# A change to a kernel

A Trainium2 kernel in Tile for eight cores. Each change is traced through the code before it is run; then its result is given, and at the end why.

## The inputs

From the reference program:

~~~python
kernel_name = 'mk_prb_d1_jaxref_r8_7a5701'
~~~

The reference program's inputs, by name, type and shape, before any split over the cores:

~~~text
L0_attn_x: bfloat16 [16, 512, 128]
L0_attn_Wqkv: bfloat16 [128, 384]
L0_attn_bqkv: bfloat16 [384]
L0_attn_Wout: bfloat16 [128, 128]
L0_attn_bout: bfloat16 [128]
L0_ffn_router_w1: bfloat16 [128, 128]
L0_ffn_router_w2: bfloat16 [128, 16]
L0_ffn_w1: bfloat16 [16, 128, 256]
L0_ffn_w2: bfloat16 [16, 128, 256]
L0_ffn_w3: bfloat16 [16, 256, 128]
~~~

## The kernel

This version passes the check below. Lines that stand in the diff are not repeated here, as marked.

~~~python
from contextlib import ExitStack
import ml_dtypes
import numpy as np
import concourse.bass as bass
from concourse import mybir
BF = mybir.dt.bfloat16
F32 = mybir.dt.float32
F16 = mybir.dt.float16
U32 = mybir.dt.uint32
ACT = mybir.ActivationFunctionType
ALU = mybir.AluOpType
AX = mybir.AxisListType
PSUM = bass.MemoryType.PSUM
def input_shard_spec():
    return {"L0_attn_x": (("core_a", "core_b", "hbm"), None, None)}
def _rope_table():
    theta = 10000.0 ** (-np.arange(0, 8, 2, dtype=np.float32) / 8)
# ... lines 18 to 24 stand in the diff
    wqkv, bqkv = ins["L0_attn_Wqkv"], ins["L0_attn_bqkv"]
    wout, bout = ins["L0_attn_Wout"], ins["L0_attn_bout"]
    rw1, rw2 = ins["L0_ffn_router_w1"], ins["L0_ffn_router_w2"]
    w1, w2, w3 = ins["L0_ffn_w1"], ins["L0_ffn_w2"], ins["L0_ffn_w3"]
    d_rope = nc.inline_tensor(_rope_table(), name="rope")
    d_id32 = nc.inline_tensor(np.eye(128, dtype=np.float32), name="id32")
    d_id16 = nc.inline_tensor(np.eye(128).astype(ml_dtypes.bfloat16), name="id16")
    d_iotap = nc.inline_tensor(
        (np.arange(128)[:, None] + 128 * np.arange(4)[None, :]).astype(np.float32), name="iotap")
    d_top = nc.dram_tensor("top_scratch", [2, 64, 32], F32)
    d_iota = nc.inline_tensor(
        np.broadcast_to(np.arange(512), (128, 512)).astype(np.float16).copy(), name="iota")
    with ExitStack() as es:
# ... lines 38 to 71 stand in the diff
        for q in range(2):
            s = slice(8 * q, 8 * q + 8)
            nc.sync.dma_start(out=w1_sb[:, s, :], in_=w1[s, :, :].rearrange("e d f -> d e f"))
# ... lines 75 to 88 stand in the diff
        def pads(b):
            nc.gpsimd.memset(qaug[b][:, :, :, 24:32], 0.0)
# ... lines 91 to 137 stand in the diff
        xh = [const.tile([128, 512], BF, name=f"xh{b}") for b in range(2)]
# ... lines 139 to 163 stand in the diff
        def st_b(b, t):
            pq = pq_of[b, t]
            tr = work.tile([128, 2, 16, 8], F32, name="trope", tag="trope")
# ... lines 167 to 192 stand in the diff
                    aug[:, t, 4 * hg:4 * hg + 4, :].rearrange("p n s -> p (n s)"), id16[:])
            d = dst[:, :, 128 * t:128 * t + 128]
            if b == 0 and which == 0:
                nc.vector.tensor_copy(d, pt[:])
# ... lines 197 to 253 stand in the diff
            rl = work.tile([128, 2, 4, 1], F32, name="rl", tag="rl")
            nc.vector.reciprocal(rl[:], po[:, :, :, 8:9])
            nc.vector.tensor_tensor(
                attn[b][:, 2 * qh:2 * qh + 2, 32 * hg:32 * hg + 32].rearrange(
                    "p i (g d) -> p i g d", d=8),
                po[:, :, :, 0:8], rl[:].to_broadcast([128, 2, 4, 8]), ALU.mult)
        NEG = -3.0e38
        logits = const.tile([64, 512], F32, name="logits")
        top = const.tile([64, 2, 32], F32, name="top")
        sinfo = const.tile([128, 2, 8], F32, name="sinfo")
        irow = const.tile([128, 2, 512], F32, name="irow")
        sel = const.tile([128, 8, 512], BF, name="sel")
        selT = const.tile([128, 8, 512], BF, name="selT")
        xgT = const.tile([128, 2, 16, 32], BF, name="xgT")
# ... lines 268 to 286 stand in the diff
            nc.scalar.copy(logits[:], pl[:])
        idx = const.tile([64, 32], U32, name="idx")
        tv = const.tile([64, 32], F32, name="tv")
        nm = const.tile([64, 1], F32, name="nm")
        z = const.tile([64, 2], F32, name="z")
        ev = const.tile([64, 32], F32, name="ev")
        cur = {0: logits}
        def topk(r, part):
            s = slice(8 * r, 8 * r + 8)
            if part == 0:
                nc.vector.max(tv[:, s], cur[r][:])
                if r == 0:
                    nc.vector.tensor_scalar(nm[:], tv[:, 0:1], -1.0, None, ALU.mult)
                    junk = work.tile([64, 512], BF, name="junk", tag="junk")
                    nc.scalar.activation(junk[:], logits[:], ACT.Exp, bias=nm[:],
                                         accum_out=z[:, 0:1])
            elif part == 1:
                nc.vector.max_index(idx[:, s], tv[:, s], cur[r][:])
            else:
                cur[r + 1] = work.tile([64, 512], F32, name="lg", tag="lg")
# ... lines 307 to 345 stand in the diff
                        nc.tensor.matmul(
                            pg[:, wi, e, c, :].rearrange("p (b s) -> p b s", b=2),
# ... lines 348 to 391 stand in the diff
                st_a(0, t)
            if 1 <= t < 5:
                st_b(0, t - 1)
                st_c(0, t - 1)
# ... lines 396 to 405 stand in the diff
        LAG = 3
# ... lines 407 to 467 stand in the diff
~~~

## The check

Each version is built for the chip and then run in the instruction-level simulator with its race detector on. The run must end, and the outputs must be finite and agree with the reference within bounds. A version can fail by a data race, a semaphore race, a deadlock, NaN or inf, wrong values, a read of memory that it has not written, or a refusal by the build. The simulator fills memory that was never written with NaN and refuses most reads of bytes that still belong to an earlier tile. Tile gives a tile its slot at its first write; tiles of one tag take their slots in the order in which the code first writes them, while other ready work may be reordered; a deadlock over slots is found when the kernel is built.

## Change 1, to the kernel above

~~~diff
--- before.py
+++ after.py
@@ -18,7 +18,7 @@
     freqs = np.arange(512, dtype=np.float32)[:, None] * theta[None, :]
     emb = np.concatenate([np.sin(freqs), np.cos(freqs)], axis=-1)
     both = np.stack([emb / np.sqrt(8.0), emb], axis=1).astype(np.float32)
-    return np.ascontiguousarray(both.reshape(4, 128, 2, 8).transpose(1, 0, 2, 3))
+    return np.ascontiguousarray(both.reshape(128, 4, 2, 8))
 def kernel(tc, ins, outs):
     nc = tc.nc
     x, out = ins["L0_attn_x"], outs[0]
@@ -38,34 +38,37 @@
         const = es.enter_context(tc.tile_pool(name="const", bufs=1))
         work = es.enter_context(tc.tile_pool(name="work", bufs=2))
         ps_s = es.enter_context(tc.tile_pool(name="ps_s", bufs=2, space=PSUM))
-        ps_t = es.enter_context(tc.tile_pool(name="ps_t", bufs=2, space=PSUM))
-        ps_m = es.enter_context(tc.tile_pool(name="ps_m", bufs=2, space=PSUM))
+        ps_t = es.enter_context(tc.tile_pool(name="ps_t", bufs=3, space=PSUM))
+        ps_v = es.enter_context(tc.tile_pool(name="ps_v", bufs=1, space=PSUM))
+        man = es.enter_context(tc.manual_schedule(engines={
+            mybir.EngineType.PE, mybir.EngineType.Activation, mybir.EngineType.DVE,
+            mybir.EngineType.Pool}))
         x_sb = const.tile([128, 8, 128], BF, name="x_sb")
-        xr = x[:, :, :].rearrange("b (t p) d -> p b t d", p=128)
-        for b in range(2):
-            nc.sync.dma_start(out=x_sb[:, 4 * b:4 * b + 4, :], in_=xr[:, b])
-        wq_sb = const.tile([128, 384], BF, name="wq_sb")
-        nc.scalar.dma_start(out=wq_sb[:], in_=wqkv[:, :])
-        bq_sb = const.tile([1, 384], BF, name="bq_sb")
-        nc.scalar.dma_start(out=bq_sb[:], in_=bqkv[:].unsqueeze(0))
+        xr = x[:, :, :].rearrange("b (p t) d -> p b t d", t=4)
+        w_hi = const.tile([128, 384], BF, name="w_hi")
+        bias = const.tile([128, 384], BF, name="bias")
         rope = const.tile([128, 4, 2, 8], F32, name="rope_sb")
+        id32 = const.tile([128, 128], F32, name="id32_sb")
+        id16 = const.tile([128, 128], BF, name="id16_sb")
+        nc.sync.dma_start(out=x_sb[:, 0:4, :], in_=xr[:, 0])
+        nc.scalar.dma_start(out=w_hi[:], in_=wqkv[:, :])
+        nc.scalar.dma_start(out=bias[0:1, :], in_=bqkv[:].unsqueeze(0))
+        nc.sync.dma_start(out=id32[:], in_=d_id32[:, :])
         nc.scalar.dma_start(out=rope[:], in_=d_rope[:, :, :, :])
-        id32 = const.tile([128, 128], F32, name="id32_sb")
-        nc.sync.dma_start(out=id32[:], in_=d_id32[:, :])
-        id16 = const.tile([128, 128], BF, name="id16_sb")
         nc.sync.dma_start(out=id16[:], in_=d_id16[:, :])
-        iota = const.tile([128, 512], F16, name="iota_sb")
-        nc.sync.dma_start(out=iota[:], in_=d_iota[:, :])
+        nc.sync.dma_start(out=x_sb[:, 4:8, :], in_=xr[:, 1])
+        rw1_b = const.tile([128, 128], BF, name="rw1_b")
+        nc.sync.dma_start(out=rw1_b[:], in_=rw1[:, :])
+        rw2_b = const.tile([128, 16], BF, name="rw2_b")
+        nc.sync.dma_start(out=rw2_b[:], in_=rw2[:, :])
         iotap = const.tile([128, 4], F32, name="iotap_sb")
         nc.sync.dma_start(out=iotap[:], in_=d_iotap[:, :])
         wo_sb = const.tile([128, 128], BF, name="wo_sb")
         nc.sync.dma_start(out=wo_sb[:], in_=wout[:, :])
         bo_sb = const.tile([128, 128], BF, name="bo_sb")
         nc.sync.dma_start(out=bo_sb[:], in_=bout[:].partition_broadcast(128))
-        rw1_b = const.tile([128, 128], BF, name="rw1_b")
-        nc.sync.dma_start(out=rw1_b[:], in_=rw1[:, :])
-        rw2_b = const.tile([128, 16], BF, name="rw2_b")
-        nc.sync.dma_start(out=rw2_b[:], in_=rw2[:, :])
+        iota = const.tile([128, 512], F16, name="iota_sb")
+        nc.sync.dma_start(out=iota[:], in_=d_iota[:, :])
         w1_sb = const.tile([128, 16, 256], BF, name="w1_sb")
         w2_sb = const.tile([128, 16, 256], BF, name="w2_sb")
         w3_sb = const.tile([128, 16, 2, 128], BF, name="w3_sb")
@@ -75,14 +78,13 @@
             nc.sync.dma_start(out=w2_sb[:, s, :], in_=w2[s, :, :].rearrange("e d f -> d e f"))
             nc.sync.dma_start(out=w3_sb[:, s, :, :],
                               in_=w3[s, :, :].rearrange("e (c f) d -> f e c d", f=128))
-        eps = const.tile([128, 1], F32, name="eps")
-        nc.vector.memset(eps[:], 1e-5)
+        warm = const.tile([128, 512], BF, name="warm")
+        nc.vector.memset(warm[:], 0.0)
         ones = const.tile([128, 128], BF, name="ones")
         nc.vector.memset(ones[:], 1.0)
-        warm = const.tile([128, 512], BF, name="warm")
-        nc.vector.memset(warm[:], 0.0)
-        bias = const.tile([128, 384], BF, name="bias")
-        nc.gpsimd.memset(bias[:], 0.0)
+        nc.vector.memset(bias[32:33, :], 0.0)
+        dumA = const.tile([128, 1], F32, name="dumA")
+        nc.scalar.activation(dumA[:], ones[:, 0:1], ACT.Exp)
         qaug = [const.tile([128, 4, 16, 32], BF, name=f"qaug{b}") for b in range(2)]
         kaug = [const.tile([128, 4, 16, 32], BF, name=f"kaug{b}") for b in range(2)]
         vaug = [const.tile([128, 4, 16, 32], BF, name=f"vaug{b}") for b in range(2)]
@@ -91,47 +93,33 @@
             nc.gpsimd.memset(kaug[b][:, :, :, 24:32], 1.0)
             nc.gpsimd.memset(vaug[b][:, :, :, 8:32], 1.0)
         pads(0)
-        man = es.enter_context(tc.manual_schedule(engines={
-            mybir.EngineType.PE, mybir.EngineType.Activation, mybir.EngineType.DVE}))
-        for _ in range(18):
-            pw = ps_m.tile([128, 512], F32, name="p_w", tag="m")
-            nc.tensor.matmul(pw[:, 0:384], lhsT=ones[:], rhs=warm[:, 0:384], start=True, stop=True)
-        w_hi = const.tile([128, 384], BF, name="w_hi")
-        w_lo = const.tile([128, 256], BF, name="w_lo")
-        w_eff = const.tile([128, 256], F32, name="w_eff")
-        b_eff = const.tile([1, 256], F32, name="b_eff")
-        b_lo = const.tile([1, 256], BF, name="b_lo")
-        def rotfold(src, dst):
+        for _ in range(14):
+            pw = ps_t.tile([128, 512], F32, name="p_w", tag="t")
+            nc.tensor.matmul(pw[:, 0:384], lhsT=warm[:, 0:128], rhs=warm[:, 0:384],
+                             start=True, stop=True)
+        w_rot = const.tile([128, 256], BF, name="w_rot")
+        def rotate(src, dst):
             s3 = src[:, 0:256].rearrange("p (h d) -> p h d", d=8)
-            d3 = dst[:].rearrange("p (h d) -> p h d", d=8)
-            nc.gpsimd.tensor_sub(d3[:, :, 0:4], s3[:, :, 0:4], s3[:, :, 1::2])
-            nc.gpsimd.tensor_add(d3[:, :, 4:8], s3[:, :, 4:8], s3[:, :, 0::2])
-        rotfold(wq_sb, w_eff)
-        rotfold(bq_sb, b_eff)
-        nc.gpsimd.tensor_copy(w_hi[:, 0:256], w_eff[:])
-        nc.gpsimd.tensor_copy(w_hi[:, 256:384], wq_sb[:, 256:384])
-        nc.gpsimd.tensor_sub(w_lo[:], w_eff[:], w_hi[:, 0:256])
-        nc.gpsimd.tensor_copy(bias[0:1, 0:256], b_eff[:])
-        nc.gpsimd.tensor_copy(bias[0:1, 256:384], bq_sb[:, 256:384])
-        nc.gpsimd.tensor_sub(b_lo[:], b_eff[:], bias[0:1, 0:256])
-        nc.gpsimd.tensor_copy(bias[32:33, 0:256], b_lo[:])
+            d3 = dst[:, 0:256].rearrange("p (h d) -> p h d", d=8)
+            nc.gpsimd.tensor_scalar(d3[:, :, 0:4], s3[:, :, 1::2], -1.0, None, ALU.mult)
+            nc.gpsimd.tensor_copy(d3[:, :, 4:8], s3[:, :, 0::2])
+        rotate(w_hi, w_rot)
+        rotate(bias[0:1, :], bias[32:33, :])
+        bias2 = bias
         stats = const.tile([128, 8, 6], F32, name="stats")
         mv = const.tile([128, 8, 2], F32, name="mv")
-        std = const.tile([128, 8], F32, name="std")
         rstd = const.tile([128, 8], F32, name="rstd")
         xn = const.tile([128, 8, 128], F32, name="xn")
         xnb = const.tile([128, 8, 128], BF, name="xnb")
         xres = const.tile([128, 8, 128], F32, name="xres")
         def ln_stats(b):
+            s = slice(4 * b, 4 * b + 4)
             for t in range(4 * b, 4 * b + 4):
                 nc.vector.bn_stats(stats[:, t, :], x_sb[:, t, :])
             for t in range(4 * b, 4 * b + 4):
                 nc.vector.bn_aggr(mv[:, t, :], stats[:, t, :])
-            s = slice(4 * b, 4 * b + 4)
-            nc.scalar.activation(std[:, s], mv[:, s, 1], ACT.Sqrt, bias=eps[:])
+            nc.gpsimd.tensor_scalar(rstd[:, s], mv[:, s, 1], 1e-5, -0.5, ALU.add, ALU.pow)
         def ln_apply(b, eng):
-            s = slice(4 * b, 4 * b + 4)
-            nc.vector.reciprocal(rstd[:, s], std[:, s])
             for t in range(4 * b, 4 * b + 4):
                 eng.tensor_scalar(xn[:, t, :], x_sb[:, t, :], mv[:, t, 0:1],
                                   rstd[:, t:t + 1], ALU.subtract, ALU.mult)
@@ -139,25 +127,39 @@
         xl = [const.tile([128, 512], BF, name=f"xl{b}") for b in range(2)]
         qT = [const.tile([128, 4, 512], BF, name=f"qT{b}") for b in range(2)]
         kT = [const.tile([128, 4, 512], BF, name=f"kT{b}") for b in range(2)]
-        pool_ps = {0: (ps_t, "t"), 1: (ps_m, "m")}
+        def tps(name, shape=(128, 512), dt=F32):
+            return ps_t.tile(list(shape), dt, name=name, tag="t")
+        def sps(name):
+            return ps_s.tile([128, 2, 512], F32, name=name, tag="s")
         def xpose_x(b):
-            p = ps_m.tile([128, 512], F32, name="p_xnT", tag="m")
-            for t in range(4):
-                nc.tensor.transpose(p[:, 128 * t:128 * t + 128], xn[:, 4 * b + t, :], id32[:])
-            for u in range(2):
-                s = slice(256 * u, 256 * u + 256)
-                nc.scalar.copy(xh[b][:, s], p[:, s])
-                nc.vector.tensor_tensor(xl[b][:, s], p[:, s], xh[b][:, s], ALU.subtract)
+            if b == 0:
+                pp = sps("p_xnT")
+                for u in range(2):
+                    p = pp[:, u, 0:256]
+                    for t in range(2):
+                        nc.tensor.transpose(p[:, 128 * t:128 * t + 128], xn[:, 2 * u + t, :], id32[:])
+                    s = slice(256 * u, 256 * u + 256)
+                    nc.scalar.copy(xh[b][:, s], p)
+                    nc.vector.tensor_tensor(xl[b][:, s], p, xh[b][:, s], ALU.subtract)
+            else:
+                p = tps("p_xnT")
+                for t in range(4):
+                    nc.tensor.transpose(p[:, 128 * t:128 * t + 128], xn[:, 4 + t, :], id32[:])
+                xf = work.tile([128, 512], F32, name="xf", tag="xf")
+                nc.scalar.copy(xh[b][:], p[:])
+                nc.scalar.copy(xf[:], p[:])
+                nc.gpsimd.tensor_sub(xl[b][:], xf[:], xh[b][:])
         pq_of, tr_of = {}, {}
         def st_a(b, t):
-            if b == 0:
-                pq = ps_s.tile([128, 2, 512], F32, name="p_qkv", tag="s")[:, 0, 0:384]
-            else:
-                pq = ps_m.tile([128, 512], F32, name="p_qkv", tag="m")[:, 0:384]
+            pq = sps("p_qkv")[:, 0, 0:384]
             ts = slice(128 * t, 128 * t + 128)
-            nc.tensor.matmul(pq, lhsT=ones[:], rhs=bias[:], start=True, stop=False)
+            nc.tensor.matmul(pq, lhsT=ones[0:1, :], rhs=bias[0:1, :], start=True, stop=False)
             nc.tensor.matmul(pq, lhsT=xh[b][:, ts], rhs=w_hi[:], start=False, stop=False)
-            nc.tensor.matmul(pq[:, 0:256], lhsT=xh[b][:, ts], rhs=w_lo[:], start=False, stop=False,
+            nc.tensor.matmul(pq[:, 0:256], lhsT=ones[32:33, :], rhs=bias[32:33, 0:256], start=False,
+                             stop=False, skip_group_check=True)
+            nc.tensor.matmul(pq[:, 0:256], lhsT=xh[b][:, ts], rhs=w_rot[:], start=False, stop=False,
+                             skip_group_check=True)
+            nc.tensor.matmul(pq[:, 0:256], lhsT=xl[b][:, ts], rhs=w_rot[:], start=False, stop=False,
                              skip_group_check=True)
             nc.tensor.matmul(pq, lhsT=xl[b][:, ts], rhs=w_hi[:], start=False, stop=True)
             pq_of[b, t] = pq
@@ -167,26 +169,30 @@
             nc.vector.tensor_tensor(
                 tr[:], pq[:, 0:256].rearrange("p (q h d) -> p q h d", q=2, d=8),
                 rope[:, t, :, :].unsqueeze(2).to_broadcast([128, 2, 16, 8]), ALU.mult)
-            nc.scalar.copy(vaug[b][:, t, :, 0:8],
-                           pq[:, 256:384].rearrange("p (h d) -> p h d", d=8))
+            vs = pq[:, 256:384].rearrange("p (h d) -> p h d", d=8)
+            if b == 0:
+                nc.scalar.copy(vaug[b][:, t, :, 0:8], vs)
+            else:
+                nc.vector.tensor_copy(vaug[b][:, t, :, 0:8], vs)
             tr_of[b, t] = tr
         def st_c(b, t):
             tr = tr_of[b, t]
             qa, ka = qaug[b][:, t], kaug[b][:, t]
-            nc.scalar.copy(qa[:, :, 0:16].rearrange("p n (r d) -> p n r d", d=8),
-                           tr[:, 0].unsqueeze(2).to_broadcast([128, 16, 2, 8]))
+            qd = qa[:, :, 0:16].rearrange("p n (r d) -> p n r d", d=8)
+            qs = tr[:, 0].unsqueeze(2).to_broadcast([128, 16, 2, 8])
             kd = ka[:, :, 0:32].rearrange("p n (r d) -> p n r d", d=16)[:, :, :, 0:8]
             ks = tr[:, 1].unsqueeze(2).to_broadcast([128, 16, 2, 8])
             if b == 0:
                 nc.vector.tensor_copy(kd, ks)
+                nc.scalar.copy(qd, qs)
             else:
-                nc.scalar.copy(kd, ks)
+                nc.gpsimd.tensor_copy(kd, ks)
+                nc.gpsimd.tensor_copy(qd, qs)
             nc.gpsimd.tensor_sub(ka[:, :, 8:16], tr[:, 1], ka[:, :, 0:8])
             nc.gpsimd.tensor_sub(qa[:, :, 16:24], tr[:, 0], qa[:, :, 0:8])
         def st_d(b, t, which):
-            pool, tag = pool_ps[b]
             aug, dst = ((kaug[b], kT[b]), (qaug[b], qT[b]))[which]
-            pt = pool.tile([128, 4, 128], BF, name="p_tr", tag=tag)
+            pt = tps("p_tr", (128, 4, 128), BF)
             for hg in range(4):
                 nc.tensor.transpose(
                     pt[:, hg, :],
@@ -197,57 +203,53 @@
             else:
                 nc.scalar.copy(d, pt[:])
         blocks = [(b, qh, hg) for b in range(2) for qh in range(2) for hg in range(4)]
-        ngm_of, pT_of, pv_of, oT_of = {}, {}, {}, {}
+        pT_of, pv_of, oT_of, qm_of = {}, {}, {}, {}
         def smax(k, i, gp):
             b, qh, hg = blocks[k]
-            if (i, gp) == (0, 0):
-                ngm_of[k] = work.tile([128, 2, 4], BF, name="ngm", tag="ngm")
             qs = 256 * qh + 128 * i
-            ps = ps_s.tile([128, 2, 512], F32, name="p_s", tag="s")
+            ps = sps("p_s")
             for j in range(2):
                 r = slice(64 * gp + 32 * j, 64 * gp + 32 * j + 24)
                 nc.tensor.matmul(ps[:, j, :], lhsT=qT[b][r, hg, qs:qs + 128],
                                  rhs=kT[b][r, hg, :], start=True, stop=True)
-            nc.vector.tensor_reduce(ngm_of[k][:, i, 2 * gp:2 * gp + 2], ps[:], AX.X, ALU.max,
+            h0 = 4 * hg + 2 * gp
+            nc.vector.tensor_reduce(qaug[b][:, 2 * qh + i, h0:h0 + 2, 24], ps[:], AX.X, ALU.max,
                                     negate=True)
-        def mrows(k):
+        def qmax(k):
             b, qh, hg = blocks[k]
-            pm = ps_m.tile([4, 256], BF, name="p_m", tag="m")
+            pm = tps("p_m", (128, 256), BF)
             for i in range(2):
-                nc.tensor.transpose(pm[:, 128 * i:128 * i + 128], ngm_of[k][:, i, :], id16[:])
-            mrow = work.tile([4, 256], BF, name="mrow", tag="mrow")
-            nc.scalar.copy(mrow[:], pm[:])
-            for g in range(4):
-                nc.sync.dma_start(
-                    out=qT[b][32 * g + 24:32 * g + 25, hg, 256 * qh:256 * qh + 256],
-                    in_=mrow[g:g + 1, :])
+                nc.tensor.transpose(
+                    pm[:, 128 * i:128 * i + 128],
+                    qaug[b][:, 2 * qh + i, 4 * hg:4 * hg + 4, :].rearrange("p n s -> p (n s)"), id16[:])
+            qm_of[k] = work.tile([128, 256], BF, name="qm", tag="qm")
+            nc.scalar.copy(qm_of[k][:], pm[:])
         attn = [const.tile([128, 4, 128], BF, name=f"attn{b}") for b in range(2)]
         def expo(k, kk, g):
             b, qh, hg = blocks[k]
             if (kk, g) == (0, 0):
                 pT_of[k] = work.tile([128, 4, 4, 256], BF, name="pT", tag="pT")
             r = slice(32 * g, 32 * g + 25)
-            st = ps_t.tile([128, 2, 256], F32, name="p_st", tag="t")
+            st = tps("p_st", (128, 2, 256))
             for j in range(2):
                 kt = 2 * kk + j
                 nc.tensor.matmul(st[:, j, :], lhsT=kT[b][r, hg, 128 * kt:128 * kt + 128],
-                                 rhs=qT[b][r, hg, 256 * qh:256 * qh + 256], start=True, stop=True)
+                                 rhs=qm_of[k][r, :], start=True, stop=True)
             nc.scalar.activation(pT_of[k][:, g, 2 * kk:2 * kk + 2, :], st[:], ACT.Exp)
-        def pvmm(k):
+        def pvmm(k, kt):
             b, qh, hg = blocks[k]
-            pv = ps_m.tile([128, 256], F32, name="p_pv", tag="m")
-            pv_of[k] = pv
-            for kt in range(4):
-                for g in range(4):
-                    nc.tensor.matmul(pv[32 * g:32 * g + 32, :],
-                                     lhsT=vaug[b][:, kt, 4 * hg + g, :],
-                                     rhs=pT_of[k][:, g, kt, :], start=kt == 0, stop=kt == 3)
-        def oevac(k):
-            oT_of[k] = work.tile([128, 256], F32, name="oT", tag="oT")
-            nc.scalar.copy(oT_of[k][:], pv_of[k][:])
+            if kt == 0:
+                pv_of[k] = ps_v.tile([128, 256], F32, name="p_pv", tag="v")
+            for g in range(4):
+                nc.tensor.matmul(pv_of[k][32 * g:32 * g + 32, :],
+                                 lhsT=vaug[b][:, kt, 4 * hg + g, :],
+                                 rhs=pT_of[k][:, g, kt, :], start=kt == 0, stop=kt == 3)
+            if kt == 3:
+                oT_of[k] = work.tile([128, 256], F32, name="oT", tag="oT")
+                nc.scalar.copy(oT_of[k][:], pv_of[k][:])
         def onorm(k):
             b, qh, hg = blocks[k]
-            po = ps_m.tile([128, 2, 4, 32], F32, name="p_o", tag="m")
+            po = sps("p_o")[:, 0, 0:256].rearrange("p (i g s) -> p i g s", i=2, g=4)
             for i in range(2):
                 nc.tensor.transpose(po[:, i].rearrange("p g s -> p (g s)"),
                                     oT_of[k][:, 128 * i:128 * i + 128], id32[:])
@@ -268,19 +270,20 @@
         eo = const.tile([128, 8, 128], BF, name="eo")
         hT = const.tile([128, 16, 2, 2, 32], BF, name="hT")
         rw2_f = const.tile([128, 32], F32, name="rw2_f")
-        nc.gpsimd.memset(rw2_f[:], 0.0)
-        nc.gpsimd.tensor_scalar(rw2_f[:, 0:16], rw2_b[:], 0.5, 0.0, ALU.mult, ALU.add)
         hid = {}
         def router1(b):
-            ph = ps_m.tile([128, 512], F32, name="p_h", tag="m")
+            ph = tps("p_h")
             nc.tensor.matmul(ph[:], lhsT=rw1_b[:], rhs=xh[b][:], start=True, stop=False)
             nc.tensor.matmul(ph[:], lhsT=rw1_b[:], rhs=xl[b][:], start=False, stop=True)
             th = work.tile([128, 512], F32, name="th", tag="th")
             nc.scalar.activation(th[:], ph[:], ACT.Tanh, scale=0.5)
+            hf = work.tile([128, 512], F32, name="xf", tag="xf")
+            nc.scalar.copy(hf[:], ph[:])
             hid[b] = work.tile([128, 512], F32, name="hid", tag="hid")
-            nc.vector.scalar_tensor_tensor(hid[b][:], th[:], 1.0, ph[:], ALU.add, ALU.mult)
+            nc.gpsimd.tensor_mul(th[:], th[:], hf[:])
+            nc.gpsimd.tensor_add(hid[b][:], th[:], hf[:])
         def router2():
-            pl = ps_m.tile([64, 512], F32, name="p_l", tag="m")
+            pl = tps("p_l", (64, 512))
             for b in range(2):
                 nc.tensor.matmul(pl[32 * b:32 * b + 32, :], lhsT=rw2_f[:], rhs=hid[b][:],
                                  start=True, stop=True)
@@ -307,39 +310,39 @@
                 nc.vector.match_replace(cur[r + 1][:], tv[:, s], cur[r][:], NEG)
         def topw():
             nc.scalar.activation(ev[:], tv[:], ACT.Exp, bias=nm[:], accum_out=z[:, 1:2])
+            nc.gpsimd.tensor_copy(top[:, 0, :], idx[:])
+        def topw2():
             den = work.tile([64, 2], F32, name="den", tag="den")
             nc.vector.scalar_tensor_tensor(den[:, 0:1], z[:, 0:1], 1e-9, z[:, 1:2],
                                            ALU.mult, ALU.add)
             nc.vector.reciprocal(den[:, 1:2], den[:, 0:1])
-            nc.gpsimd.tensor_copy(top[:, 0, :], idx[:])
             nc.vector.tensor_scalar(top[:, 1, :], ev[:], den[:, 1:2], 0.5, ALU.mult, ALU.mult)
             nc.sync.dma_start(out=d_top[:, :, :].rearrange("c p s -> p c s"), in_=top[:])
             for b in range(2):
                 nc.sync.dma_start(
                     out=irow[:, b, :],
                     in_=d_top[0, 32 * b:32 * b + 16, :].flatten().partition_broadcast(128))
+            for b in range(2):
                 for c in range(2):
                     nc.sync.dma_start(
                         out=sinfo[:, c, 4 * b:4 * b + 4],
                         in_=d_top[c, 32 * b:32 * b + 16, :].flatten().rearrange("(j p) -> p j", p=128),
                         allow_slow_non_contiguous=True)
-        def onehots():
-            for b in range(2):
-                for t in range(4):
-                    nc.gpsimd.tensor_scalar(selT[:, 4 * b + t, :], irow[:, b, :],
-                                            iotap[:, t:t + 1], None, ALU.is_equal)
-            for j in range(8):
-                nc.gpsimd.tensor_scalar(sel[:, j, :], iota[:], sinfo[:, 0, j:j + 1], None,
-                                        ALU.is_equal)
+        def mk_selT(b):
+            for t in range(4):
+                nc.gpsimd.tensor_scalar(selT[:, 4 * b + t, :], irow[:, b, :],
+                                        iotap[:, t:t + 1], None, ALU.is_equal)
+        def mk_sel(j):
+            nc.gpsimd.tensor_scalar(sel[:, j, :], iota[:], sinfo[:, 0, j:j + 1], None,
+                                    ALU.is_equal)
         def dispatch(b):
-            px = ps_m.tile([128, 512], F32, name="p_xg", tag="m")
+            px = tps("p_xg")
             for t in range(4):
                 nc.tensor.matmul(px[:], lhsT=xnb[:, 4 * b + t, :], rhs=selT[:, 4 * b + t, :],
                                  start=t == 0, stop=t == 3)
             nc.scalar.copy(xgT[:, b].rearrange("p e s -> p (e s)"), px[:])
-        pg_of, th_of = {}, {}
         def ffn_in(e2):
-            pg = ps_m.tile([128, 2, 2, 2, 64], F32, name="p_g", tag="m")
+            pg = tps("p_g", (128, 2, 2, 2, 64))
             for e in range(2):
                 for c in range(2):
                     for wi, w in enumerate((w1_sb, w2_sb)):
@@ -348,44 +351,63 @@
                             lhsT=w[:, 2 * e2 + e, 128 * c:128 * c + 128],
                             rhs=xgT[:, :, 2 * e2 + e, :], start=True, stop=True)
             th = work.tile([128, 256], F32, name="fth", tag="fth")
-            gate = pg[:, 0].rearrange("p e c n -> p (e c n)")
-            val = pg[:, 1].rearrange("p e c n -> p (e c n)")
-            nc.scalar.activation(th[:], gate, ACT.Tanh, scale=0.5)
-            u = work.tile([128, 256], F32, name="fu", tag="fu")
-            nc.vector.scalar_tensor_tensor(u[:], th[:], 1.0, gate, ALU.add, ALU.mult)
-            nc.vector.tensor_tensor(
-                hT[:, 2 * e2:2 * e2 + 2].rearrange("p e c b s -> p (e c b s)"), u[:], val, ALU.mult)
-        def ffn_out(j):
-            b, e4 = j // 4, j % 4
-            pe = ps_m.tile([128, 128], F32, name="p_eo", tag="m")
-            for c in range(2):
-                for el in range(4):
-                    e = 4 * e4 + el
-                    nc.tensor.matmul(pe[32 * el:32 * el + 32, :], lhsT=hT[:, e, c, b, :],
-                                     rhs=w3_sb[:, e, c, :], start=c == 0, stop=c == 1)
-            nc.scalar.activation(eo[:, j, :], pe[:], ACT.Copy, scale=sinfo[:, 1, j:j + 1])
-        y = const.tile([128, 8, 128], BF, name="y")
-        aT_of = {}
-        def final_a(b, qh):
-            pa = ps_m.tile([128, 256], BF, name="p_at", tag="m")
+            nc.scalar.activation(th[:], pg[:, 0].rearrange("p e c n -> p (e c n)"), ACT.Tanh, scale=0.5)
+            gv = work.tile([128, 2, 256], F32, name="fgv", tag="fgv")
+            nc.scalar.copy(gv[:], pg[:].rearrange("p w e c n -> p w (e c n)"))
+            m = work.tile([128, 2, 256], F32, name="fm", tag="fm")
+            nc.gpsimd.tensor_mul(m[:, 0], gv[:, 0], gv[:, 1])
+            nc.gpsimd.tensor_mul(m[:, 1], m[:, 0], th[:])
+            nc.gpsimd.tensor_add(hT[:, 2 * e2:2 * e2 + 2].rearrange("p e c b s -> p (e c b s)"),
+                                 m[:, 0], m[:, 1])
+        def ffn_out(j0):
+            pe = tps("p_eo", (128, 2, 128))
+            for jj in range(2):
+                b, e4 = (j0 + jj) // 4, (j0 + jj) % 4
+                for c in range(2):
+                    for el in range(4):
+                        e = 4 * e4 + el
+                        nc.tensor.matmul(pe[32 * el:32 * el + 32, jj, :], lhsT=hT[:, e, c, b, :],
+                                         rhs=w3_sb[:, e, c, :], start=c == 0, stop=c == 1)
+            for jj in range(2):
+                j = j0 + jj
+                nc.scalar.activation(eo[:, j, :], pe[:, jj], ACT.Copy, scale=sinfo[:, 1, j:j + 1])
+        units = [(b, qh) for b in range(2) for qh in range(2)]
+        y = {u: const.tile([128, 256], BF, name=f"y{u[0]}{u[1]}") for u in units}
+        every = {u: const.tile([128, 8, 256], BF, name=f"every{u[0]}{u[1]}") for u in units}
+        aT_of, cc_of = {}, {}
+        def open_cc():
+            cc_of[0] = es.enter_context(tc.collective(
+                replica_groups=[list(range(8))], shared_outs=[every[u][:] for u in units], sems=4))
+        def final_a(u):
+            b, qh = u
+            pa = tps("p_at", (128, 256), BF)
             for i in range(2):
                 nc.tensor.transpose(pa[:, 128 * i:128 * i + 128], attn[b][:, 2 * qh + i, :], id16[:])
-            aT_of[b, qh] = work.tile([128, 256], BF, name="aT", tag="aT")
-            nc.scalar.copy(aT_of[b, qh][:], pa[:])
-        def final_b(b, qh):
-            pf = ps_m.tile([128, 2, 128], F32, name="p_f", tag="m")
+            aT_of[u] = work.tile([128, 256], BF, name="aT", tag="aT")
+            nc.scalar.copy(aT_of[u][:], pa[:])
+        def final_b(u):
+            b, qh = u
+            pf = sps("p_f")[:, 0, 0:256].rearrange("p (i d) -> p i d", i=2)
             for i in range(2):
                 q0 = 256 * qh + 128 * i
                 for j in range(4):
                     nc.tensor.matmul(pf[:, i, :], lhsT=sel[:, 4 * b + j, q0:q0 + 128],
                                      rhs=eo[:, 4 * b + j, :], start=j == 0, stop=False)
-                nc.tensor.matmul(pf[:, i, :], lhsT=aT_of[b, qh][:, 128 * i:128 * i + 128],
+                nc.tensor.matmul(pf[:, i, :], lhsT=aT_of[u][:, 128 * i:128 * i + 128],
                                  rhs=wo_sb[:], start=False, stop=True)
             t0 = 4 * b + 2 * qh
-            nc.vector.tensor_tensor(y[:, t0:t0 + 2, :], pf[:], xres[:, t0:t0 + 2, :], ALU.add)
+            nc.vector.tensor_tensor(y[u][:].rearrange("p (i d) -> p i d", i=2), pf,
+                                    xres[:, t0:t0 + 2, :], ALU.add)
+            cc, n = cc_of[0], 2 * b + qh
+            inc = cc.remote_dma_broadcast_einops(every[u][:], y[u][:], remote_sem=cc.sems[n],
+                                                 repeat="R p f -> S p R f")
+            cc.wait_inc(cc.sems[n], inc, acquire=[every[u][:]])
+            nc.sync.dma_start(
+                out=out[:, :, :].rearrange("(r b) (p t) d -> b p r (t d)", b=2, t=4)[
+                    b, :, :, 256 * qh:256 * qh + 256],
+                in_=every[u][:])
         ln_stats(0)
         ln_apply(0, nc.vector)
-        ln_stats(1)
         xpose_x(0)
         for t in range(7):
             if t < 4:
@@ -396,10 +418,11 @@
             if 2 <= t < 6:
                 st_d(0, t - 2, 0)
                 st_d(0, t - 2, 1)
-        for t in range(8):
-            nc.gpsimd.tensor_copy(xnb[:, t, :], xn[:, t, :]) if t < 4 else None
+        def rw2_prep():
+            nc.gpsimd.memset(rw2_f[:], 0.0)
+            nc.gpsimd.tensor_scalar(rw2_f[:, 0:16], rw2_b[:], 0.5, 0.0, ALU.mult, ALU.add)
         def late_pool():
-            for t in range(4, 8):
+            for t in range(8):
                 nc.gpsimd.tensor_copy(xnb[:, t, :], xn[:, t, :])
             for t in range(8):
                 nc.gpsimd.tensor_add(xres[:, t, :], x_sb[:, t, :], bo_sb[:])
@@ -407,61 +430,60 @@
         extra = {}
         def at(step, fn, *args):
             extra.setdefault(step, []).append(lambda: fn(*args))
-        at(0, pads, 1)
+        at(0, ln_stats, 1)
         at(0, ln_apply, 1, nc.gpsimd)
-        at(2, xpose_x, 1)
+        at(0, rw2_prep)
+        at(1, router1, 0)
+        at(3, xpose_x, 1)
+        at(3, pads, 1)
+        at(5, router1, 1)
+        at(8, router2)
         for t in range(4):
-            at(4 + 2 * t, st_a, 1, t)
-            at(5 + 2 * t, st_b, 1, t)
-            at(5 + 2 * t, st_c, 1, t)
-            at(7 + 2 * t, st_d, 1, t, 0)
-            at(8 + 2 * t, st_d, 1, t, 1)
-        at(3, router1, 0)
-        at(6, router1, 1)
-        at(9, late_pool)
-        at(9, router2)
+            at(6 + 3 * t, st_a, 1, t)
+            at(6 + 3 * t, st_b, 1, t)
+            at(6 + 3 * t, st_c, 1, t)
+            at(9 + 3 * t, st_d, 1, t, 0)
+            at(10 + 3 * t, st_d, 1, t, 1)
+        at(14, open_cc)
+        at(18, late_pool)
         s = 10
         for r in range(4):
             for part in range(3 if r < 3 else 2):
-                at(s // 1, topk, r, part)
+                at(s, topk, r, part)
                 s += 1
-        at(21, topw)
-        at(23, onehots)
-        at(36, dispatch, 0)
-        at(37, dispatch, 1)
+        at(s, topw)
+        at(s + 2, topw2)
+        at(25, mk_selT, 0)
+        at(25, mk_selT, 1)
+        at(35, dispatch, 0)
+        at(36, dispatch, 1)
         for e2 in range(8):
-            at(39 + e2, ffn_in, e2)
+            at(38 + int(1.5 * e2), ffn_in, e2)
         for j in range(8):
-            at(48 + j, ffn_out, j)
-        at(55, final_a, 0, 0)
-        at(56, final_a, 0, 1)
-        at(57, final_b, 0, 0)
-        at(58, final_b, 0, 1)
-        at(60, final_a, 1, 0)
-        at(62, final_b, 1, 0)
+            at(46 + j, mk_sel, j)
+        for j in range(4):
+            at(50 + j, ffn_out, 2 * j)
+        at(54, final_a, (0, 0))
+        at(55, final_b, (0, 0))
+        at(56, final_a, (0, 1))
+        at(57, final_b, (0, 1))
+        BASE = 4 + LAG
+        at(4 * 11 + BASE + 8, final_a, (1, 0))
+        at(4 * 11 + BASE + 9, final_b, (1, 0))
         for k in range(16):
-            at(4 * k + 4, mrows, k)
-            at(4 * k + 4 + LAG + 5, pvmm, k)
-            at(4 * k + 4 + LAG + 5, oevac, k)
-            at(4 * k + 4 + LAG + 7, onorm, k)
-        at(4 * 15 + 4 + LAG + 8, final_a, 1, 1)
-        at(4 * 15 + 4 + LAG + 9, final_b, 1, 1)
-        for d in range(64 + LAG + 14):
+            at(4 * k + 5, qmax, k)
+            for kt in range(4):
+                at(4 * k + BASE + 2 + kt, pvmm, k, kt)
+            at(4 * k + BASE + 6, onorm, k)
+        at(4 * 15 + BASE + 7, final_a, (1, 1))
+        at(4 * 15 + BASE + 8, final_b, (1, 1))
+        for d in range(64 + BASE + 8):
             if d < 64:
                 smax(d // 4, (d % 4) // 2, d % 2)
-            e = d - 4 - LAG
+            e = d - BASE
             if 0 <= e < 64:
                 for c in range(2):
                     n = 2 * (e % 4) + c
                     expo(e // 4, n // 4, n % 4)
             for fn in extra.get(d, ()):
                 fn()
-        every = const.tile([128, 8, 1024], BF, name="every")
-        yf = y[:].rearrange("p t d -> p (t d)")
-        with tc.collective(replica_groups=[list(range(8))], shared_outs=[every[:]], sems=1) as cc:
-            (recv,) = cc.sems
-            inc = cc.remote_dma_broadcast_einops(every[:], yf, remote_sem=recv, repeat="R p f -> S p R f")
-            cc.wait_inc(recv, inc, acquire=[every[:]])
-        nc.sync.dma_start(
-            out=out[:, :, :].rearrange("(r b) (t p) d -> p r (b t) d", r=8, p=128),
-            in_=every[:].rearrange("p r (n d) -> p r n d", d=128))
~~~

### Trace

**1. Inventory, in diff order.**
- `_rope_table`: row order becomes `reshape(128, 4, 2, 8)`.
- Pools: `ps_t` bufs 3, new `ps_v` bufs 1, `ps_m` gone. `man` opens earlier and adds Pool.
- Loads: `xr` becomes `(p t)`; `w_hi` and `bias[0:1]` are loaded directly.
- `eps` goes; `bias[32:33]` gets a memset; `dumA` is new. Warm matmuls move to tag "t".
- `rotfold` becomes `rotate`; `std` becomes a Pool `pow`.
- `xpose_x`, `st_a` to `st_d`: new tags, row-sliced bias matmuls, work moved to Pool for b=1.
- `mrows` becomes `qmax`; the row maximum goes into `qaug` slot 24.
- `pvmm` is split by `kt`; `onorm`, router, FFN and final are re-tagged.
- One collective becomes four broadcasts on `cc.sems[0..3]`, opened at step 14.
- The schedule table is rewritten.

**2. Token order.** Do rope, x, selection and output agree? x tile t, partition p now holds position 4p+t. `both.reshape(128, 4, 2, 8)` puts position 4p+t at [p, t]. Columns of `xh` are 128t+p, so top-k indices count in that permuted order. `iotap[p, t]` is p+128t, and `sel` slices `q0:q0+128` use the same order. Keys are summed over, so their permutation cancels. The output view `(p t) d -> b p r (t d)`, cut at `256*qh`, holds t = 2qh and 2qh+1, which is `y[u]`'s (i d). All agree.

**3. PSUM space.** `ps_s` holds 2 tiles of 4096 bytes, 4 banks; `ps_t` 3 banks; `ps_v` 1. The sum is exactly 8. The largest "t" tiles (`p_h`, `p_g`, `p_st`) are 2048 bytes, one bank. It fits.

**4. Rotation and bias.** `rotate` writes `-s3[1::2]` to 0:4 and `s3[0::2]` to 4:8, so w_hi + w_rot equals the old folded weight, with both terms exact in bf16. `xl` meets `w_rot` and `w_hi`, so all four products are present. Is unwritten `bias` read? Only `bias[0:1, :]` (DMA) and `bias[32:33, 0:256]` (memset, then both halves of each head from Pool) are used. The Pool write from partition 0 to 32 has the shape of the removed `tensor_copy(bias[32:33, 0:256], b_lo[:])`. No unwritten byte is reached.

**5. Row tiles in `st_a`.** Could the K=1 matmuls on rows 0 and 32 collide in one bank? The Trainium skill's PSUM page says different row tiles may not write one bank at the same time. The order is row 0, K=128 `xh`/`w_hi`, row 32, K=128 `w_rot`. The two small tiles are never neighbours: a full-array matmul stands between them, and the TensorE page gives matmuls starting and completing in program order. `start=True` comes once, over all 384 columns, so later matmuls accumulate. Whether a checker looks past the full-array matmul is not shown; this remains a small risk.

**6. Layer norm.** `rstd` = (var+1e-5)^-0.5 on Pool from SBUF `mv`, before `ln_apply` on DVE or Pool. No PSUM operand is involved. The Trainium skill does not list ALU operations for Pool, so `pow` legality is an open but weak doubt.

**7. Slots, tag "s".** `p_xnT` is read inside `xpose_x(0)`. `st_a(0,0)` and `st_a(0,1)` use two slots; `st_a(0,2)` needs the first, whose readers in `st_b(0,0)` were written one trip earlier. In the main loop `p_s`, `p_qkv` (b=1), `p_o` and `p_f` are each allocated and read in one call. Every slot wait points to earlier code, so engine order closes no cycle.

**8. Slots, "t", "v", and work.** Tag "t" tiles are consumed in their own call. `pv_of[k]` opens at 4k+9 (BASE=7), ends at 4k+12 with the copy to `oT`; k+1 opens at 4k+13. `pT_of[k]` is written 4k+7 to 4k+10, last read 4k+12; k+2 writes at 4k+15. `qm_of[k]` is written at 4k+5, read 4k+7 to 4k+10; k+2 at 4k+13. The slots suffice each time.

**9. Split PV.** Is `pT` ready for each `kt`? e%4 = 0, 1 gives kk=0 for g 0..3 at 4k+7 and 4k+8; kt=0 and 1 run at 4k+9 and 4k+10. kk=1 is written at 4k+9 and 4k+10; kt=2 and 3 run at 4k+11 and 4k+12. For k=15 that ends at step 72. Four groups in one bank lie in four quadrants, so each `first_mm` clears only its own.

**10. Row maximum through `qaug`.** `smax` writes slot 24 of heads h0 and h0+1, shape [128, 2]. Across gp and i, steps 4k..4k+3 fill all four heads and both tiles before `qmax` at 4k+5. The transpose puts slot 24 at row 32g+24, inside `r = 32g:32g+25`; `kT` row 24 is 1.0 from `pads`. For b=1, `pads` at 3 and `st_d` up to 19 precede `smax` at 32, so the memset cannot erase a maximum. The bf16 maximum cancels against the ones columns of `vaug`. The values hold.

**11. Pool operands.** Moved Pool work must avoid PSUM. `xf`, `hf` and `gv` are scalar copies into SBUF; b=1 `kd`/`qd` copies read `tr` in SBUF. The products match: (1+th)·gate·val and (1+th)·h.

**12. FFN and final order.** `rw2_prep` at 0 precedes `router2` at 8. `late_pool` at 18 fills `xnb` before `dispatch` at 35. `ffn_in` ends at 48, `ffn_out` starts at 50. `sel` 0..3 come at 46 to 49 and `eo` 0..3 at 50 and 51, before `final_b` at 55. `onorm(11)` at 57 precedes `final_a((1,0))` at 59; `onorm(15)` at 73 precedes 74. The loop runs to 78, so step 75 is executed. In `pe`, jj=1 restarts a quadrant only after jj=0's chain there has finished, so the cleared bits cost nothing.

**13. Broadcasts.** Each unit has its own `y[u]`, `every[u]` and semaphore n = 2b+qh, with one wait per semaphore; sharing is absent. `cc.wait_inc(cc.sems[n], inc, acquire=[every[u][:]])` precedes each output DMA. Every core issues its send before its own wait in the same unit order, so no circular wait appears. The exit stack closes `cc` before `man` and the pools. The internals of the collective are not printed.

**14. Weighing.** No certain fault emerged. The riskiest new access is the row-32 bias matmul into an open bank, closed by the intervening `lhsT=xh[b][:, ts], rhs=w_hi[:]` matmul. Next is the collective held open across other work, closed by separate semaphores and acquires. The version is expected to pass, with residual doubt on builder checks.

Verdict before the run: it passes the check (chance of passing: 75 in 100).

### Result

The version was refused by the build.

~~~text
AssertionError: tensor_scalar on nc.gpsimd: op0=add and op1=pow must each be one of bypass, add, subtract, mult, max, min, is_equal, is_gt, is_ge, is_le, is_lt, the Pool engine's TENSOR_SCALAR op set (neuron-cc: NCC_IXCG966 "Instruction engine check failed (Pool)"; a bit-vector op pair is a Vector-engine-only form there, NCC_IBIR766). not_equal and the bit-vector ops run on nc.vector.tensor_scalar; divide, pow, mod and abs_max on neither engine's tensor_scalar
~~~

## Trying a fix

Step 6 left the legality of `pow` open as a weak doubt; the build settles it. The message refuses `nc.gpsimd.tensor_scalar` with op0=add and op1=pow. The line is the one change 1 put into `ln_stats`: `rstd` from `mv[:, s, 1]` with 1e-5, -0.5, `ALU.add`, `ALU.pow`. It replaced a Sqrt activation followed by a vector reciprocal. The message also says that `pow` and `divide` run on neither engine's tensor_scalar, so moving the line to `nc.vector` cures nothing. A repair has to supply (var + 1e-5)^-0.5 from allowed instructions: the `std` and `eps` tiles, Sqrt on ScalarE, reciprocal on VectorE. The other printed Pool `tensor_scalar` calls use only mult, add, subtract and is_equal, so they stay.

~~~diff
--- before.py
+++ after.py
@@ -81,4 +81,6 @@
         warm = const.tile([128, 512], BF, name="warm")
         nc.vector.memset(warm[:], 0.0)
+        eps = const.tile([128, 1], F32, name="eps")
+        nc.vector.memset(eps[:], 1e-5)
         ones = const.tile([128, 128], BF, name="ones")
         nc.vector.memset(ones[:], 1.0)
@@ -109,4 +111,5 @@
         stats = const.tile([128, 8, 6], F32, name="stats")
         mv = const.tile([128, 8, 2], F32, name="mv")
+        std = const.tile([128, 8], F32, name="std")
         rstd = const.tile([128, 8], F32, name="rstd")
         xn = const.tile([128, 8, 128], F32, name="xn")
@@ -119,5 +122,6 @@
             for t in range(4 * b, 4 * b + 4):
                 nc.vector.bn_aggr(mv[:, t, :], stats[:, t, :])
-            nc.gpsimd.tensor_scalar(rstd[:, s], mv[:, s, 1], 1e-5, -0.5, ALU.add, ALU.pow)
+            nc.scalar.activation(std[:, s], mv[:, s, 1], ACT.Sqrt, bias=eps[:])
+            nc.vector.reciprocal(rstd[:, s], std[:, s])
         def ln_apply(b, eng):
             for t in range(4 * b, 4 * b + 4):
~~~

The Sqrt and reciprocal forms stood in the passing kernel, so the refused pair is gone. In the manual order `ln_stats` issues aggregate, Sqrt, reciprocal, and `ln_apply` follows for both values of b; the new waits point only to earlier code. `eps` and `std` add 64 bytes per partition. The main risk is a fault that the refusal hid: the row-32 bias matmul, or the collective opened at step 14 with four semaphores. Chance of passing: 72 in 100.

The patched version failed with a data race.

~~~text
concourse.bass_interp.WorkerRaceCondition: Worker process crashed during simulation: 1 (exit code 1), 2 (exit code 1), 3 (exit code 1), 4 (exit code 1), 5 (exit code 1), 6 (exit code 1), 7 (exit code 1), 8 (exit code 1)
Worker 1 raised bass_rust.PsumBankConflict: PSUM bank conflict (core 0): PE WRITE(p_qkv_259) and the earlier PE WRITE(p_qkv_259) both use PSUM bank 2, partitions 0-31, and nothing orders them: the earlier instruction is PE instruction #34 and engine PE is only synchronized with PE instructions through #30. PSUM collision: two Tensor Engine matmuls from different row tiles (stationary operands at SBUF partitions 0 and 32, tiling mode 32x128) write the same PSUM bank quadrant (partitions 0-127 and 0-127) without ordering. The PE array runs different row tiles of one tiling mode concurrently; on  [cut]
[cut]
~~~

### A second try, on top of the first

The first fault is gone: the build accepts the Sqrt and reciprocal. A second one that it hid now shows; the message is cut. In `st_a`, the matmul on `ones[0:1, :]` and the later one on `ones[32:33, :]` are row tiles 0 and 32 of mode 32x128, and both write `p_qkv` in bank 2. The earlier is PE instruction #34, while PE is synchronized only through #30. Step 5 relied on the full-array `xh` matmul between them, but the race detector does not count it as an order. The change had split one K=128 bias matmul in two. A repair has to bring both bias rows through one row tile. One matmul of `ones[:]` with `bias[:]` does so, if the other rows are zero; the memset must precede the DMA into row 0. Other printed tiles write one bank from one row tile between waits.

~~~diff
--- before.py
+++ after.py
@@ -48,4 +48,5 @@
         w_hi = const.tile([128, 384], BF, name="w_hi")
         bias = const.tile([128, 384], BF, name="bias")
+        nc.vector.memset(bias[:], 0.0)
         rope = const.tile([128, 4, 2, 8], F32, name="rope_sb")
         id32 = const.tile([128, 128], F32, name="id32_sb")
@@ -85,5 +86,4 @@
         ones = const.tile([128, 128], BF, name="ones")
         nc.vector.memset(ones[:], 1.0)
-        nc.vector.memset(bias[32:33, :], 0.0)
         dumA = const.tile([128, 1], F32, name="dumA")
         nc.scalar.activation(dumA[:], ones[:, 0:1], ACT.Exp)
@@ -158,8 +158,6 @@
             pq = sps("p_qkv")[:, 0, 0:384]
             ts = slice(128 * t, 128 * t + 128)
-            nc.tensor.matmul(pq, lhsT=ones[0:1, :], rhs=bias[0:1, :], start=True, stop=False)
+            nc.tensor.matmul(pq, lhsT=ones[:], rhs=bias[:], start=True, stop=False)
             nc.tensor.matmul(pq, lhsT=xh[b][:, ts], rhs=w_hi[:], start=False, stop=False)
-            nc.tensor.matmul(pq[:, 0:256], lhsT=ones[32:33, :], rhs=bias[32:33, 0:256], start=False,
-                             stop=False, skip_group_check=True)
             nc.tensor.matmul(pq[:, 0:256], lhsT=xh[b][:, ts], rhs=w_rot[:], start=False, stop=False,
                              skip_group_check=True)
~~~

All matmuls into `p_qkv` are now K=128, so no two row tiles meet in its bank, and the bias matmul has the form of the passing kernel. The sum is unchanged: row 0 plus row 32 in columns 0 to 255, row 0 alone in the rest, since row 32 is zero there. The memset precedes the DMA in the code, and Tile orders the two writes. What remains is a fault in the later steps or in the four broadcasts, which the simulator had not yet reached. Chance of passing: 76 in 100.

The patched version passed the check.

The run confirms the patched version in the simulator; it was not run on a chip. For the check the patch cures both faults. It gives up the Pool form of `rstd`, the K=1 bias matmuls and the early load of `bias[0:1, :]`, which now waits for the memset. A rotated bias in its own tile at partition 0, multiplied from `ones[0:1, :]`, was another place to mend; that was not run. The second try says that a repair has to bring both bias rows through one row tile. That is too strict: a wait that orders the two writes would also meet the rule.

## Why change 1 failed

The first rule comes from the build's message: both operations of a Pool `tensor_scalar` must belong to that form's accepted set. Before the change `rstd` came from a Sqrt activation on ScalarE and a reciprocal on DVE, so no Pool `tensor_scalar` used `pow`.

The second is the PSUM rule of the Trainium skill: different row tiles may not write one bank at the same time, and software must keep them apart. The detector wants an order between two such writes, and a matmul of another tiling mode between them does not supply it. One K=128 bias matmul had left only one row tile in the bank.

On a chip. The build refuses this version, so no program exists and nothing reaches a chip.

The trace in hindsight. On the first fault two steps went wrong. Step 6 reached the right line and then filed it as "an open but weak doubt". That weighting had no support. The printed code gave a warning: every other printed Pool `tensor_scalar` uses only `mult`, `add`, `subtract` or `is_equal`, and `pow` was new in that form. Step 14 then dropped the doubt from its two riskiest items.

Step 5 found the pair of row tiles and named the right rule, but took the matmul between them for an order. It rated what remained "a small risk", and step 14 called the access closed. The race detector refused that pair once the build went through.

Step 13 argues from each core sending "before its own wait". By default `cc.wait_inc` only declares a count and holds no engine; the output DMA reading `every[u]` waits through `acquire=`. Step 7 says the b=1 `p_qkv` is allocated and read in one call, but `st_a` writes it and `st_b` reads it, in the same schedule step. Neither error bears on the two faults. The recounted numbers in steps 8, 9 and 12 hold, and the patched version passed with those lines as they were.

To carry over. When a change moves arithmetic into a Pool `tensor_scalar`, check each of its two operations against the set that form accepts, which excludes `pow`. An operation that appears nowhere else in that form is a leading suspect for a build refusal. When a change slices a matmul onto other partitions, list the row tiles that write each PSUM bank, and do not count a full-array matmul between two of them as an order.
